# A change to a kernel

A Trainium2 kernel in raw Bass. Each change is traced through the code before it is run; then its result is given, and at the end why.

## The inputs

From the reference program:

~~~python
kernel_name = 'mk_recurrent_d1_jaxref_r8_870a1b'
~~~

The reference program's inputs, by name, type and shape:

~~~text
L0_attn_x: float32 [16, 256, 128]
L0_attn_w_q: float32 [128, 128]
L0_attn_w_k: float32 [8, 128]
L0_attn_w_v: float32 [8, 128]
L0_attn_w_out: float32 [128, 128]
L0_attn_softmax_scale: float32 [1]
L0_ffn_norm_scale: float32 [128]
L0_ffn_gate_w: float32 [128, 8]
L0_ffn_gate_b: float32 [8]
L0_ffn_mlp1_w: float32 [8, 128, 512]
L0_ffn_mlp1_b: float32 [8, 512]
L0_ffn_mlp2_w: float32 [8, 256, 128]
L0_ffn_mlp2_b: float32 [8, 128]
~~~

## The kernel

This version passes the check below. Parts that the changes do not touch are left out, as marked.

~~~python
# ... lines 1 to 4 stand in the diff
from concourse.alu_op_type import AluOpType as ALU
ACT = mybir.ActivationFunctionType
F32 = mybir.dt.float32
BF16 = mybir.dt.bfloat16
I32 = mybir.dt.int32
AX = mybir.AxisListType.X
P = 128
B, S, D = 16, 256, 128
HEADS = 16
DK = D // HEADS
TOKENS = B * S
TILES = TOKENS // P
# ... lines 17 to 31 stand in the diff
    return bass.AP(ap.tensor, ap.offset, dims[:at] + [[0, times]] + dims[at:])
def await_ge(eng, semaphore, value, passed):
    eng.wait_ge(semaphore, value)
    if not isinstance(value, int):
        eng.sem_inc(passed, 1)
def build(nc, x, wq, w24, wout, nscale, gate_b, w1, b1, w2, b2, scale, out):
    ctx = ExitStack()
    with ctx:
        def sb(name, shape, dt=F32):
            return ctx.enter_context(nc.sbuf_tensor(name, shape, dt))
# ... lines 42 to 56 stand in the diff
        ns_col = sb("ns_col", [P, 1])
# ... lines 58 to 76 stand in the diff
        lnb = sb("lnb", [P, 8, TILES])
# ... lines 78 to 99 left out
        rs = sb("rs", [P, 10, TILES])
# ... lines 101 to 135 stand in the diff
        ex_bank = [ps[:, 0, :], ps[:, 1, :], ps[:, 5, :]]
        mx_bank = [ps[:, 2, :], ps[:, 3, :], ps[:, 6, :]]
        BANKS = ((0, 1, 2, 0, 1, 2, 0, 1), (2, 0, 1, 2, 0, 1, 2, 1))
        pv_bank = ps[:, 4, :]
# ... lines 140 to 158 stand in the diff
        x_in = [m[f"x_in{i}"] for i in range(4)]
# ... lines 160 to 169 left out
        def attention(eng, step):
# ... lines 171 to 175 left out
            for u in range(UNITS - 4, UNITS):
                step(u, u)
# ... lines 178 to 192 stand in the diff
            xv = x.rearrange("(t p) d -> p t d", p=P)
# ... lines 194 to 201 stand in the diff
            ):
                sp.dma_start(dst, src).then_inc(m["w_in"], 16)
            def load_q(u, n, g, gn):
                await_ge(sp, q_w[gn % 2], 32 * (g // 2) + 32, m["sp_passed"])
# ... lines 206 to 217 left out
            await_ge(sp, m["kst_sb"], 1, m["sp_passed"])
            await_ge(sp, m["v_ok"], 1, m["sp_passed"])
            load_k(k_max[:, 0, :], 0, km_in[0])
            load_k(k_max[:, 1, :], 1, km_in[1])
# ... lines 222 to 240 stand in the diff
                if -1 <= n <= UNITS - 2:
                    await_ge(sp, m["mT_sb"], u + 2, m["sp_passed"])
# ... lines 243 to 262 left out
            for u in range(-1, 8):
                turn(u, u)
                if u >= 0:
# ... lines 266 to 301 stand in the diff
                sp.dma_start(yb[:, g, :, :], yv[:, 4 * g:4 * g + 4, :]).then_inc(yb_in[g], 16)
# ... lines 303 to 310 left out
        def _(pool):
            gp = nc.gpsimd
            count = [0]
            def link(ins):
                count[0] += 1
                ins.then_inc(m["prow"], 1)
                await_ge(pool, m["prow"], count[0], m["pool_passed"])
            link(gp.memset(ones_f[:, :], 1.0))
            link(gp.affine_select(out=ident[:, :], in_=ones_f[:, :], compare_op=ALU.is_equal, fill=0.0, base=0,
                                  pattern=[[-1, P]], channel_multiplier=1))
            gp.tensor_copy(ident_b[:, :], ident[:, :]).then_inc(m["ident_ok"], 1)
            link(gp.memset(k_rows[:, :, KROWS:P], 0.0))
            gp.memset(k_rows[:, :, MROW:MROW + 3], 1.0).then_inc(m["krow_in"], 1)
# ... lines 324 to 343 stand in the diff
                gp.memset(pow8[:, i:i + 1], float(8 ** i))
            gp.memset(scan[:, :, :], 0.0).then_inc(m["const_in"], 1)
            def split_q(g, n):
# ... lines 347 to 356 left out
                await_ge(pool, m["qpart"], 4 * g + 3, m["pool_passed"])
                gp.tensor_tensor(q_parts[:, r, 2, :], q_rest[:, r, :], q_parts[:, r, 1, :],
                                 ALU.subtract).then_inc(m["qpart"], 1)
                await_ge(pool, m["qpart"], 4 * g + 4, m["pool_passed"])
# ... lines 361 to 367 stand in the diff
                if n >= 2:
                    await_ge(pool, scat[r], 32 * ((t - r) // 2), m["pool_passed"])
                gp.tensor_copy(r_col[:, r, :], lnb[:, 1, bass.ds(t, 1)]).then_inc(m["pool_row"], 1)
                gp.tensor_tensor(t_raw[:, r, :], xn_all[:, bass.ds(t, 1), :].rearrange("p a d -> p (a d)"),
# ... lines 372 to 380 stand in the diff
                await_ge(pool, m["pool_row"], done + PER, m["pool_passed"])
                for k in range(TOPK):
                    gp.indirect_dma_start(out=sorted_dram, out_offset=bass.IndirectOffsetOnAxis(ap=pos_st[:, r, k:k + 1], axis=0),
                                          in_=row_st[:, r, k, :], in_offset=None).then_inc(scat[r], 16)
            split_q(0, 0)
            split_q(1, 1)
            with pool.Fori(1, GROUPS // 2) as it:
# ... lines 388 to 394 stand in the diff
            with pool.Fori(1, GROUPS - 1) as it:
                for r in range(4):
# ... lines 397 to 434 stand in the diff
                    if g >= 2:
# ... lines 436 to 442 left out
        def _(act):
            sc = nc.scalar
# ... lines 445 to 494 left out
            def step(u, n):
                if 0 <= n < UNITS:
                    between(u, n)
                    for k in range(CH):
                        act.wait_ge(m["exp_ps"], CH * u + k + 1)
                        if k == 0 and n >= 2:
                            act.wait_ge(m["pv_ok"], u - 1)
                        sc.activation(probs[:, n % 2, k, :], ex_bank[BANKS[n % 2][k]], ACT.Exp).then_inc(m["exp_ok"], 1)
                        if k == EVAC_S_AT:
                            evac_s(u, n)
                        if k == EVAC_M_AT and n <= UNITS - 2:
                            evac_m(u, n)
                        if k == EVAC_ON_AT:
                            evac_on(u, n)
                else:
                    if n == -2:
                        evac_kst(2)
                        evac_kst(3)
                        evac_roots()
                    evac_s(u, n)
                    between(u, n)
                    if -1 <= n <= UNITS - 2:
                        evac_m(u, n)
                    if n == -1:
                        choice_exp()
                    evac_on(u, n)
# ... lines 521 to 536 left out
            def evac_s(u, n):
                if n % 2 == 0 and 0 <= n - 4 < UNITS:
                    act.wait_ge(m["s_ps"], (u - 2) // 2)
                    if n == 4:
                        act.wait_ge(m["route_ok"], 1)
# ... lines 542 to 575 stand in the diff
        @block.tensor
        def _(pe):
            te = nc.tensor
            pe.wait_ge(m["ident_ok"], 1)
            def turn_keys(i):
                pe.wait_ge(m["krow_ok"], i // 2 + 1)
                for t in range(8):
                    last = te.transpose(key_bank[i].bitcast(BF16)[:, t * P:(t + 1) * P],
                                        k_rows[:, 8 * i + t, :], ident_b[:, :])
                last.then_inc(m["kst_ps"], 1)
            for g in range(GROUPS + 1):
                if g < GROUPS:
# ... lines 588 to 590 left out
                    for t in range(4):
                        last = te.transpose(ps[:, g % 2, t * P:(t + 1) * P], xn_all[:, 4 * g + t, :], ident[:, :])
# ... lines 593 to 692 left out
            def step(u, n):
                for k in range(CH):
                    if 0 <= n < UNITS:
                        scores_exp(u, n, k)
                    if n + 2 < UNITS:
                        scores_max(u + 2, n + 2, k)
                    if n == -2 and k == 4:
                        turn_keys(2)
                        turn_keys(3)
                    if k == PROJECT_AT:
                        project(u, n)
                    if k == TURN_O_AT:
                        turn_o(u, n)
                    if k == 2 and n == 1:
                        ranks()
                    if k == TURN_M_AT:
                        turn_m(u, n)
                    if k == TURN_ON_AT:
                        turn_on(u, n)
# ... lines 712 to 773 stand in the diff
            count = [0]
            def link(ins):
                count[0] += 1
                ins.then_inc(m["dve"], 1)
                dve.wait_ge(m["dve"], count[0])
            def statistics(h):
                dve.wait_ge(x_in[h], 16)
                for t in range(QT * h, QT * h + QT):
                    last = ve.bn_stats(st6[:, t, :], x_all[:, t, :])
                last.then_inc(m["stat"], 1)
                dve.wait_ge(m["stat"], 2 * h + 1)
                for t in range(QT * h, QT * h + QT):
                    last = ve.bn_aggr(mv[:, t, :], st6[:, t, :])
# ... lines 787 to 814 left out
            ve.tensor_scalar(w24_sb[:, 0:E], w24_sb[:, 0:E], ns_col[:, 0:1], None, ALU.mult).then_inc(m["w24_ok"], 1)
# ... lines 816 to 822 left out
            def second_half():
# ... lines 824 to 826 left out
                ve.tensor_scalar(lnb[:, 4, :], lnb[:, 7, :], EPS, None, ALU.add).then_inc(m["ms_ok"], 1)
                dve.wait_ge(m["w_in"], 16 * N_W)
# ... lines 829 to 834 stand in the diff
            def over_e(col):
                return replicated(col, E, 2)
            def over_t(row):
                return replicated(row, TILES, 1)
            def mark(ins):
                count[0] += 1
                ins.then_inc(m["dve"], 1)
            def best_two():
# ... lines 843 to 873 left out
                ve.tensor_tensor(oh_b[:, :], rt[:, 4, :], rt[:, 8, :], ALU.add).then_inc(m["oh_ok"], 1)
                dve.wait_ge(m["e_exp"], 1)
                mark(ve.tensor_scalar(rs[:, 6, :], rs[:, 5, :], 1.0, None, ALU.add))
# ... lines 877 to 884 stand in the diff
                rank = t3(1)
# ... lines 886 to 898 left out
                counts = scan[:, src, pad + (TILES - 1) * E:]
                mark(ve.tensor_tensor(t3(9), incl, tot, ALU.subtract))
                yield
                mark(ve.tensor_tensor(t3(10), t3(9), rank, ALU.add))
# ... lines 903 to 909 stand in the diff
                for i, d in enumerate((1, 2, 4)):
                    mark(ve.tensor_tensor(nt[:, i + 1, 8:16], nt[:, i, 8:16], nt[:, i, 8 - d:16 - d], ALU.add))
# ... lines 912 to 918 stand in the diff
                for k, oh in enumerate((4, 8)):
                    mark(ve.tensor_tensor(t3(9), t3(oh), t3(11), ALU.mult))
                    yield
# ... lines 922 to 941 stand in the diff
                return next(part, True)
# ... lines 943 to 988 left out
            def step(u, n):
# ... lines 990 to 1008 left out
                else:
                    if n == UNITS - 2:
                        split_m(u + 1, n + 1, 1)
                        split_m(u + 1, n + 1, 2)
# ... lines 1013 to 1043 stand in the diff
                if choice == 0 and on_pool(g):
# ... lines 1045 to 1067 left out
def kernel(L0_attn_x, L0_attn_w_q, L0_attn_w_k, L0_attn_w_v, L0_attn_w_out, L0_attn_softmax_scale,
# ... lines 1069 to 1080 left out
    a["wout"] = np.ascontiguousarray(wo.reshape(D, D).T)
# ... lines 1082 to 1089 stand in the diff
    a["scale"] = np.ascontiguousarray(L0_attn_softmax_scale)
# ... lines 1091 to 1097 left out
~~~

## The check

Each version is built for the chip and then run in the instruction-level simulator with its race detector on. The run must end, and the outputs must be finite and agree with the reference within bounds. A version can fail by a data race, a semaphore race, a deadlock, NaN or inf, wrong values, a read of memory that it has not written, or a refusal by the build. The simulator fills memory that was never written with NaN and refuses most reads of bytes that still belong to an earlier tile.

## Change 1, to the kernel above

~~~diff
--- before.py
+++ after.py
@@ -1,4 +1,5 @@
 from contextlib import ExitStack
+import math
 import numpy as np
 import concourse.bass as bass
 from concourse import mybir
@@ -17,15 +18,20 @@
 GROUPS = TILES // 4
 E, INNER, TOPK = 8, 256, 2
 LIMIT, ALPHA, EPS = 7.0, 1.702, 1e-5
+GLU_TOP = ALPHA * LIMIT / (1.0 + math.exp(-ALPHA * LIMIT))
 UNITS = 2 * B
 HU = HEADS // 2
 UCOLS = HU * S
 CH = 8
 KROWS = 9 * DK
 MROW = 96
-SORTED = TOPK * TOKENS // P + E
-PAIRS = SORTED // 2
-ROW = D + 4
+ROWS = 2 * P
+BLOCKS = TOPK * TOKENS // ROWS + E
+SORTED = 2 * BLOCKS
+ROW = D + 2
+W_SLOTS, X_SLOTS, Y_SLOTS, HID = 3, 8, 4, 3
+PAD_TILES = 2 * Y_SLOTS
+STEPS = TOKENS // ROWS
 BIG = 3.0e38
 def replicated(ap, times, at):
     dims = [list(d) for d in ap.ap]
@@ -42,15 +48,19 @@
         def sem(name):
             return ctx.enter_context(nc.semaphore(name))
         q_dram = nc.dram_tensor("q_dram", [B, 3, P, S], BF16, kind="Internal").ap()
-        bias_dram = nc.dram_tensor("bias_dram", [3, E * 2 * INNER + E * D], BF16, kind="Internal").ap()
+        bias_dram = nc.dram_tensor("bias_dram", [3, E * D], BF16, kind="Internal").ap()
         sorted_dram = nc.dram_tensor("sorted_dram", [SORTED * P, ROW], F32, kind="Internal").ap()
-        y_dram = nc.dram_tensor("y_dram", [TOPK * TOKENS + SORTED * P, D], F32, kind="Internal").ap()
+        y_dram = nc.dram_tensor("y_dram", [TOPK * TOKENS + PAD_TILES * P, D], F32, kind="Internal").ap()
         x_all = sb("x_all", [P, TILES, D])
         xn_all = sb("xn_all", [P, TILES, D])
         s_all = sb("s_all", [P, TILES, D])
-        w1_sb = sb("w1_sb", [P, E * 2 * INNER])
+        w1_st = sb("w1_st", [P, W_SLOTS, 2 * INNER])
+        b1_in = sb("b1_in", [P, E, 4])
+        b1_col = sb("b1_col", [P, E, 4])
+        b1_st = sb("b1_st", [P, W_SLOTS, 4])
+        scratch = sb("scratch", [P, 1672])
         w2_sb = sb("w2_sb", [P, E * 2 * D])
-        bias_rows = sb("bias_rows", [3, E * 2 * INNER + E * D], BF16)
+        bias_rows = sb("bias_rows", [P, E * D], BF16)
         wq_sb = sb("wq_sb", [P, D])
         wout_sb = sb("wout_sb", [P, D])
         w24_sb = sb("w24_sb", [P, 24])
@@ -58,19 +68,20 @@
         ns_row = sb("ns_row", [P, D])
         gb_row = sb("gb_row", [P, E])
         sc_col = sb("sc_col", [P, 1])
-        bias_in = sb("bias_in", [P, 40])
-        bias_rest = sb("bias_rest", [P, 2, 40])
-        bias_parts = sb("bias_parts", [P, 3, 40], BF16)
+        bias_in = sb("bias_in", [P, E])
+        bias_rest = sb("bias_rest", [P, 2, E])
+        bias_parts = sb("bias_parts", [P, 3, E], BF16)
         ident = sb("ident", [P, P])
         ident_b = sb("ident_b", [P, P], BF16)
         before = sb("before", [P, P], BF16)
         ones_b = sb("ones_b", [P, P], BF16)
         ones_f = sb("ones_f", [P, P])
         rev8 = sb("rev8", [P, E])
-        steps128 = sb("steps128", [P, TILES])
-        tile_no = sb("tile_no", [P, SORTED])
-        meta = sb("meta", [P, TILES, TOPK, 2])
-        pad_row = sb("pad_row", [P, ROW])
+        steps = sb("steps", [P, STEPS])
+        block_no = sb("block_no", [P, BLOCKS])
+        dest = sb("dest", [P, TILES, TOPK], I32)
+        weight = sb("weight", [P, TILES, TOPK])
+        pad_row = sb("pad_row", [P, PAD_TILES, ROW])
         root1 = sb("root1", [P, 1])
         st6 = sb("st6", [P, TILES, 6])
         mv = sb("mv", [P, TILES, 2])
@@ -101,35 +112,30 @@
         oh_b = sb("oh_b", [P, TILES * E], BF16)
         nt = sb("nt", [P, 6, 16])
         pos_i = sb("pos_i", [P, TILES, TOPK], I32)
-        eid_f = sb("eid_f", [P, SORTED + 16])
+        eid_f = sb("eid_f", [P, BLOCKS])
         pow8 = sb("pow8", [P, 8])
-        eid_p = sb("eid_p", [P, 10, 8])
-        eid_s = sb("eid_s", [P, 2, 10])
-        eid_i = sb("eid_i", [1, 2, 10], I32)
+        eid_p = sb("eid_p", [P, BLOCKS // 8, 8])
+        eid_s = sb("eid_s", [P, BLOCKS // 8])
+        eid_i = sb("eid_i", [1, BLOCKS // 8], I32)
         pf = probs[:, :, :, :].rearrange("p a b c -> p (a b c)")
         rt = s_all[:, 8:TILES, :].rearrange("p (i t) d -> p i (t d)", t=2)
-        scan = w1_sb[:, 0:768].rearrange("p (i c) -> p i c", i=2)
-        cmp_n = w1_sb[:, 768:1024].rearrange("p (e t) -> p e t", e=E)
-        cmp_t = w1_sb[:, 1024:1600].rearrange("p (t e) -> p t e", e=E)
-        cmp_s = w1_sb[:, 1600:1672]
+        scan = scratch[:, 0:768].rearrange("p (i c) -> p i c", i=2)
+        cmp_n = scratch[:, 768:768 + E * STEPS].rearrange("p (e t) -> p e t", e=E)
+        cmp_t = scratch[:, 1024:1024 + BLOCKS * E].rearrange("p (t e) -> p t e", e=E)
+        cmp_s = scratch[:, 1600:1600 + BLOCKS]
         k_rest = pf[:, 4672:5184].rearrange("p (i t d) -> p i t d", i=2, d=DK)
         k_rows = pf[:, 5184:7232].bitcast(BF16).rearrange("p (t c) -> p t c", c=P)
         t_raw = sb("t_raw", [P, 2, D])
         r_col = sb("r_col", [P, 2, 1])
         pos_st = sb("pos_st", [P, 2, TOPK], I32)
         row_st = sb("row_st", [P, 2, TOPK, ROW])
-        xs = sb("xs", [P, 4, 2, ROW])
-        xT = pf[:, 0:512].rearrange("p (a c) -> p a c", a=2)
-        glu = pf[:, 512:1536].rearrange("p (a c) -> p a c", a=2)
-        lin = pf[:, 1536:2560].rearrange("p (a c) -> p a c", a=2)
-        th = pf[:, 2560:3584].rearrange("p (a c) -> p a c", a=2)
-        gt = pf[:, 3584:4608].rearrange("p (a c) -> p a c", a=2)
-        hid = pf[:, 4608:5632].rearrange("p (a c) -> p a c", a=2)
-        hT = pf[:, 5632:6144]
-        ys = pf[:, 6144:7168].rearrange("p (a t c) -> p a t c", a=4, t=2)
-        pad_at = sb("pad_at", [P, 4, 2])
-        p_st = sb("p_st", [P, 4, 2])
-        dest_i = sb("dest_i", [P, 4, 2], I32)
+        xs = sb("xs", [P, X_SLOTS, 2, ROW])
+        xT = sb("xT", [P, 2, ROWS])
+        glu = pf[:, 0:1024].rearrange("p (a c) -> p a c", a=2)
+        lin = pf[:, 1024:2048].rearrange("p (a c) -> p a c", a=2)
+        top = pf[:, 2048:3072].rearrange("p (a c) -> p a c", a=2)
+        hid = pf[:, 3072:4608].rearrange("p (a c n) -> p a c n", a=HID, c=2)
+        ys = sb("ys", [P, Y_SLOTS, 2, D])
         yb = q_all[:, :].rearrange("p (a t c) -> p a t c", a=4, t=4)
         fb = qs[:, :, :].rearrange("p i c -> p (i c)").bitcast(F32).rearrange("p (a t d) -> p a t d", a=8, t=4)
         ps = ctx.enter_context(nc.psum_tensor("ps", [P, 8, 512], F32))
@@ -140,19 +146,21 @@
         key_bank = [ps[:, 6, :], ps[:, 7, :], pv_bank, ex_bank[2]]
         onT_ps, s_ps = ps[:, 7, 0:S], ps[:, 7, 0:2 * D]
         mT_ps = ps[:, 7, S:S + S // 2].bitcast(BF16)[0:3 * HU, :]
-        names = """x_in0 x_in1 x_in2 x_in3 wp_in w_in w2_in w1_in w24_ok pad_in ident_ok krow_in const_in stat var_ok std_ok ms_ok rms_ok xn_ok xT_ps xT_sb q_ps q_sb kv_ps kv_sb
+        names = """x_in0 x_in1 x_in2 x_in3 wp_in w_in w2_in w24_ok pad_in ident_ok krow_in const_in stat var_ok std_ok ms_ok rms_ok xn_ok xT_ps xT_sb q_ps q_sb kv_ps kv_sb
             krow_ok kst_ps kst_sb v_ok bias_ok bias_w bias_r dve ones_in
             qpart q_w0 q_w1 qs_in0 qs_in1 qs_in2 qs_in3 km_in0 km_in1 ke_in0 ke_in1 v_in0 v_in1
             max_ps max_ok mpart mT_ps mT_sb m_in0 m_in1 exp_ps exp_ok pv_ok oT_sb oT_ps inv_ok on_ok onT_ps onT_sb
             s_ps s_ok oh_ok rank_ps rank_sb e_ok e_exp route_ok prow pool_row scat0 scat1
-            xs_in0 xs_in1 xs_in2 xs_in3 xsT_ps xsT_sb h_ps g_ok l_ok th_ok gt_ok hid_ok hT_ps hT_sb y_ps y_ok dest_ok p_ok y_out0 y_out1 y_out2 y_out3
+            xs_in0 xs_in1 xs_in2 xs_in3 xs_in4 xs_in5 xs_in6 xs_in7 w_st0 w_st1 w_st2 xsT_ps xsT_sb h_ps glu_ok lin_ok top_ok hid_ok y_ps y_ok
+            b1_ok rows_ok y_out0 y_out1 y_out2 y_out3
             yb_in0 yb_in1 yb_in2 yb_in3 f_ok fth_ok fy_ok fp_ok silu_ok so_ok o_ok out_done pool_passed sp_passed pe_passed""".split()
         m = {n: sem(n) for n in names}
         q_w = [m["q_w0"], m["q_w1"]]
         qs_in = [m[f"qs_in{i}"] for i in range(4)]
         km_in, ke_in, v_in = ([m[f"{n}_in{i}"] for i in range(2)] for n in ("km", "ke", "v"))
         m_in = [m["m_in0"], m["m_in1"]]
-        xs_in = [m[f"xs_in{i}"] for i in range(4)]
+        xs_in = [m[f"xs_in{i}"] for i in range(X_SLOTS)]
+        w_st = [m[f"w_st{i}"] for i in range(W_SLOTS)]
         yb_in = [m[f"yb_in{i}"] for i in range(4)]
         scat = [m["scat0"], m["scat1"]]
         y_out = [m[f"y_out{i}"] for i in range(4)]
@@ -178,15 +186,14 @@
         def last_and_first(attend, expert):
             for i in range(3):
                 attend(UNITS + i, UNITS + i)
-                expert(i - 1, i - 1)
-        def experts(eng, step):
-            for q in range(2, 8):
-                step(q, q)
-            with eng.Fori(2, PAIRS // 4 - 1) as it:
-                for r in range(4):
-                    step(4 * it + r, 8 + r)
-            for q in range(PAIRS - 4, PAIRS + 2):
-                step(q, q)
+                expert(i - 1)
+        def experts(step):
+            for q in range(2, BLOCKS + 2):
+                step(q)
+        def packed_experts(eng):
+            return [eng.value_load(eid_i[0:1, i:i + 1], min_val=0, max_val=8 ** 8 - 1) for i in range(BLOCKS // 8)]
+        def expert_of(eng, words, q):
+            return eng.snap((words[q // 8] >> (3 * (q % 8))) & (E - 1))
         block = ctx.enter_context(nc.Block())
         @block.sync
         def _(sp):
@@ -194,8 +201,8 @@
             for h in range(4):
                 sp.dma_start(x_all[:, QT * h:QT * h + QT, :], xv[:, QT * h:QT * h + QT, :]).then_inc(x_in[h], 16)
             for dst, src in (
-                (bias_in[:, 0:32], b1.rearrange("(p c) -> p c", p=P)),
-                (bias_in[:, 32:40], b2.rearrange("(p c) -> p c", p=P)),
+                (b1_in[:, :, :], b1),
+                (bias_in[:, :], b2.rearrange("(p c) -> p c", p=P)),
                 (ns_row[:, :], nscale.rearrange("(a d) -> a d", a=1).to_broadcast([P, D])),
                 (gb_row[:, :], gate_b.rearrange("(a d) -> a d", a=1).to_broadcast([P, E])),
                 (wout_sb[:, :], wout),
@@ -222,19 +229,14 @@
             load_k(k_exp[:, 0, :], 0, ke_in[0])
             load_v(0, 0)
             def load_early(n):
-                if n < 4:
+                if n < 2:
                     if n == 0:
                         sp.wait_ge(m["const_in"], 1)
-                    at = n * SORTED // 4
-                    sp.dma_start(sorted_dram.rearrange("(t p) c -> p t c", p=P)[:, at:at + SORTED // 4, :],
-                                 replicated(pad_row[:, :], SORTED // 4, 1)).then_inc(m["pad_in"], 16)
-                else:
-                    if n == 4:
-                        sp.dma_start(w2_sb[:, :], w2).then_inc(m["w2_in"], 16)
-                        sp.wait_ge(m["route_ok"], 1)
-                    at = (n - 4) * E * 2 * INNER // 4
-                    sp.dma_start(w1_sb[:, at:at + E * 2 * INNER // 4], w1[:, at:at + E * 2 * INNER // 4]
-                                 ).then_inc(m["w1_in"], 16)
+                    half = BLOCKS // Y_SLOTS // 2
+                    sp.dma_start(sorted_dram.rearrange("(a p t) c -> p a (t c)", p=P, t=PAD_TILES)[:, half * n:half * n + half, :],
+                                 replicated(pad_row[:, :, :].rearrange("p t c -> p (t c)"), half, 1)).then_inc(m["pad_in"], 16)
+                elif n == 4:
+                    sp.dma_start(w2_sb[:, :], w2).then_inc(m["w2_in"], 16)
             def turn(u, n):
                 if n >= 0:
                     loads(u, n)
@@ -266,36 +268,49 @@
                     load_early(u)
                 if u == -1:
                     sp.wait_ge(m["bias_ok"], 1)
-                    n1 = E * 2 * INNER
-                    sp.dma_start(bias_dram[:, 0:n1].rearrange("i (p c) -> p i c", p=P),
-                                 bias_parts[:, :, 0:32]).then_inc(m["bias_w"], 16)
-                    sp.dma_start(bias_dram[:, n1:].rearrange("i (p c) -> p i c", p=P),
-                                 bias_parts[:, :, 32:40]).then_inc(m["bias_w"], 16)
+                    sp.dma_start(bias_dram.rearrange("i (p c) -> p i c", p=P), bias_parts[:, :, :]).then_inc(m["bias_w"], 16)
                 if u == 3:
-                    sp.wait_ge(m["bias_w"], 32)
-                    sp.dma_start(bias_rows[:, :], bias_dram).then_inc(m["bias_r"], 16)
+                    sp.wait_ge(m["bias_w"], 16)
+                    sp.wait_ge(m["rows_ok"], 1)
+                    sp.dma_start(bias_rows[0:3, :], bias_dram).then_inc(m["bias_r"], 16)
             with sp.Fori(1, 3) as it:
                 for r in range(8):
                     turn(8 * it + r, 8 + r)
             for u in range(24, UNITS):
                 turn(u, u)
-            await_ge(sp, scat[0], 8 * TOPK * TILES, m["sp_passed"])
-            await_ge(sp, scat[1], 8 * TOPK * TILES, m["sp_passed"])
-            def load_sorted(q, n):
-                if n >= 4:
-                    await_ge(sp, m["xsT_ps"], q - 3, m["sp_passed"])
-                    await_ge(sp, m["p_ok"], q - 3, m["sp_passed"])
-                    await_ge(sp, m["dest_ok"], 3 * (q - 3), m["sp_passed"])
-                sp.dma_start(xs[:, n % 4, :, :],
-                             sorted_dram[bass.ds(q * 2 * P, 2 * P), :].rearrange("(t p) c -> p t c", p=P)
-                             ).then_inc(xs_in[n % 4], 16)
+            def load_weights(q):
+                s = q % W_SLOTS
+                if q >= W_SLOTS:
+                    sp.wait_ge(m["h_ps"], 2 * (q - W_SLOTS) + 2)
+                    sp.wait_ge(m["glu_ok"], 2 * (q - W_SLOTS) + 2)
+                    sp.wait_ge(m["lin_ok"], 2 * (q - W_SLOTS) + 2)
+                e = expert_of(sp, words, q)
+                sp.dma_start(w1_st[:, s, :], w1[bass.ds(e, 1)].rearrange("a p c -> p (a c)")).then_inc(w_st[s], 16)
+                sp.dma_start(b1_st[:, s, :], b1_col[:, bass.ds(e, 1), :].rearrange("p a c -> p (a c)")).then_inc(w_st[s], 16)
+            def load_sorted(q):
+                if q >= X_SLOTS:
+                    o = q - X_SLOTS
+                    sp.wait_ge(m["xsT_ps"], o + 1)
+                    sp.wait_ge(m["y_ok"], 2 * o + 2)
+                    sp.wait_ge(y_out[o % Y_SLOTS], 32 * (o // Y_SLOTS) + 32)
+                sp.dma_start(xs[:, q % X_SLOTS, :, :],
+                             sorted_dram[q * ROWS:(q + 1) * ROWS, :].rearrange("(p t) c -> p t c", p=P)
+                             ).then_inc(xs_in[q % X_SLOTS], 16)
+            sp.wait_ge(m["route_ok"], 1)
+            sp.wait_ge(m["b1_ok"], 2)
+            words = packed_experts(sp)
+            for q in range(W_SLOTS):
+                load_weights(q)
+            sp.wait_ge(scat[0], 16 * TOPK * TILES // 2)
+            sp.wait_ge(scat[1], 16 * TOPK * TILES // 2)
             for q in range(4):
-                load_sorted(q, q)
-            with sp.Fori(1, PAIRS // 4) as it:
-                for r in range(4):
-                    load_sorted(4 * it + r, 4 + r)
+                load_sorted(q)
+            for q in range(W_SLOTS, BLOCKS):
+                if q + 1 < BLOCKS:
+                    load_sorted(q + 1)
+                load_weights(q)
             for r in range(4):
-                await_ge(sp, y_out[r], 4 * SORTED, m["sp_passed"])
+                sp.wait_ge(y_out[r], 16 * SORTED // Y_SLOTS)
             yv = y_dram[0:TOPK * TOKENS, :].rearrange("(t p k) d -> p t (k d)", p=P, k=TOPK)
             ov = out.rearrange("(t p) d -> p t d", p=P)
             for g in range(4):
@@ -324,20 +339,19 @@
             link(gp.memset(v_all[:, :, :], 0.0))
             gp.memset(v_all[:, :, DK:DK + 1], 1.0).then_inc(m["krow_in"], 1)
             gp.memset(qs[:, :, :].bitcast(F32), 0.0).then_inc(m["ones_in"], 1)
-            link(gp.memset(pad_row[:, :], 0.0))
-            link(gp.memset(pad_row[:, D + 2:D + 3], float(P)))
-            gp.iota(pad_row[:, D:D + 1], pattern=[[0, 1]], base=TOPK * TOKENS, channel_multiplier=1,
-                    allow_small_or_imprecise_dtypes=True).then_inc(m["const_in"], 1)
+            link(gp.memset(pad_row[:, :, :], 0.0))
+            gp.iota(pad_row[:, :, D:D + 1].bitcast(I32).rearrange("p t a -> p (t a)"), pattern=[[1, PAD_TILES]], base=TOPK * TOKENS,
+                    channel_multiplier=PAD_TILES).then_inc(m["const_in"], 1)
+            gp.memset(bias_rows[:, :].bitcast(F32), 0.0).then_inc(m["rows_ok"], 1)
             gp.memset(ones_b[:, :], 1.0)
             gp.affine_select(out=before[:, :], in_=ones_f[:, :], compare_op=ALU.is_gt, fill=0.0, base=0,
                              pattern=[[1, P]], channel_multiplier=-1)
             gp.iota(rev8[:, :], pattern=[[-1, E]], base=E, channel_multiplier=0, allow_small_or_imprecise_dtypes=True)
-            gp.iota(steps128[:, :], pattern=[[P, TILES]], base=0, channel_multiplier=0,
+            gp.iota(steps[:, :], pattern=[[ROWS, STEPS]], base=0, channel_multiplier=0,
                     allow_small_or_imprecise_dtypes=True)
-            gp.iota(tile_no[:, :], pattern=[[1, SORTED]], base=0, channel_multiplier=0,
+            gp.iota(block_no[:, :], pattern=[[1, BLOCKS]], base=0, channel_multiplier=0,
                     allow_small_or_imprecise_dtypes=True)
-            gp.iota(meta[:, :, :, 0], pattern=[[TOPK * P, TILES], [1, TOPK]], base=0, channel_multiplier=TOPK,
-                    allow_small_or_imprecise_dtypes=True)
+            gp.iota(dest[:, :, :], pattern=[[TOPK * P, TILES], [1, TOPK]], base=0, channel_multiplier=TOPK)
             gp.memset(row_st[:, :, :, :], 0.0)
             gp.memset(eid_f[:, :], 0.0)
             for i in range(8):
@@ -361,7 +375,7 @@
                 for b in range(2):
                     gp.dma_start(q_dram[bass.ds(2 * g + b, 1)].rearrange("a i p s -> p (a i) s"),
                                  q_parts[:, r, :, b * S:(b + 1) * S]).then_inc(q_w[r], 16)
-            PER = 6
+            PER = 7
             def scatter(t, n):
                 r = n % 2
                 done = PER * t
@@ -372,9 +386,11 @@
                                  ns_row[:, :], ALU.mult).then_inc(m["pool_row"], 1)
                 gp.tensor_copy(pos_st[:, r, :], pos_i[:, bass.ds(t, 1), :].rearrange("p a k -> p (a k)")
                                ).then_inc(m["pool_row"], 1)
-                gp.tensor_copy(row_st[:, r, :, D:D + 2], meta[:, bass.ds(t, 1), :, :].rearrange("p a k c -> p (a k) c")
-                               ).then_inc(m["pool_row"], 1)
-                await_ge(pool, m["pool_row"], done + 4, m["pool_passed"])
+                gp.tensor_copy(row_st[:, r, :, D:D + 1].bitcast(I32).rearrange("p k a -> p (k a)"),
+                               dest[:, bass.ds(t, 1), :].rearrange("p a k -> p (a k)")).then_inc(m["pool_row"], 1)
+                gp.tensor_copy(row_st[:, r, :, D + 1:D + 2].rearrange("p k a -> p (k a)"),
+                               weight[:, bass.ds(t, 1), :].rearrange("p a k -> p (a k)")).then_inc(m["pool_row"], 1)
+                await_ge(pool, m["pool_row"], done + 5, m["pool_passed"])
                 for k in range(TOPK):
                     gp.tensor_scalar(row_st[:, r, k, 0:D], t_raw[:, r, :], r_col[:, r, :], 1.0,
                                      ALU.mult, ALU.mult).then_inc(m["pool_row"], 1)
@@ -388,7 +404,7 @@
                 for h in range(2):
                     split_q(2 * it + h, 2 + h)
             await_ge(pool, m["route_ok"], 1, m["pool_passed"])
-            await_ge(pool, m["pad_in"], 64, m["pool_passed"])
+            await_ge(pool, m["pad_in"], 32, m["pool_passed"])
             await_ge(pool, m["w_in"], 16 * N_W, m["pool_passed"])
             for t in range(4):
                 scatter(t, t)
@@ -397,38 +413,14 @@
                     scatter(4 * it + r, 4 + r)
             for t in range(TILES - 4, TILES):
                 scatter(t, t)
-            def prepare(q, n):
-                r = n % 4
-                await_ge(pool, xs_in[r], 16 * ((q - r) // 4) + 16, m["pool_passed"])
-                if n >= 4:
-                    await_ge(pool, y_out[r], 32 * ((q - r) // 4), m["pool_passed"])
-                gp.tensor_tensor(pad_at[:, r, :], xs[:, r, :, D + 2], tile_no[:, bass.ds(2 * q, 2)], ALU.mult
-                                 ).then_inc(m["dest_ok"], 1)
-                await_ge(pool, m["dest_ok"], 3 * q + 1, m["pool_passed"])
-                gp.tensor_tensor(pad_at[:, r, :], xs[:, r, :, D], pad_at[:, r, :], ALU.add).then_inc(m["dest_ok"], 1)
-                await_ge(pool, m["dest_ok"], 3 * q + 2, m["pool_passed"])
-                if n >= 4:
-                    await_ge(pool, m["y_ok"], 2 * (q - 3), m["pool_passed"])
-                gp.tensor_copy(p_st[:, r, :], xs[:, r, :, D + 1]).then_inc(m["p_ok"], 1)
-                gp.tensor_copy(dest_i[:, r, :], pad_at[:, r, :]).then_inc(m["dest_ok"], 1)
-                await_ge(pool, m["dest_ok"], 3 * q + 3, m["pool_passed"])
-            def send(q, n):
-                r = n % 4
-                await_ge(pool, m["y_ok"], 2 * q + 2, m["pool_passed"])
+            for q in range(BLOCKS):
+                r = q % Y_SLOTS
+                pool.wait_ge(xs_in[q % X_SLOTS], 16 * (q // X_SLOTS) + 16)
+                pool.wait_ge(m["y_ok"], 2 * q + 2)
+                at = xs[:, q % X_SLOTS, :, D:D + 1].bitcast(I32)
                 for t in range(2):
-                    gp.indirect_dma_start(out=y_dram, out_offset=bass.IndirectOffsetOnAxis(ap=dest_i[:, r, t:t + 1], axis=0),
+                    gp.indirect_dma_start(out=y_dram, out_offset=bass.IndirectOffsetOnAxis(ap=at[:, t, :], axis=0),
                                           in_=ys[:, r, t, :], in_offset=None).then_inc(y_out[r], 16)
-            for q in range(2):
-                prepare(q, q)
-            for q in range(2):
-                send(q, q)
-                prepare(q + 2, q + 2)
-            with pool.Fori(1, PAIRS // 4) as it:
-                for r in range(4):
-                    send(4 * it + r - 2, 2 + r)
-                    prepare(4 * it + r, 4 + r)
-            for q in range(PAIRS - 2, PAIRS):
-                send(q, q)
             for g in range(GROUPS):
                 if on_pool(g + 2):
                     pool.wait_ge(yb_in[(g + 2) % 4], 16 * ((g + 2) // 4) + 16)
@@ -542,34 +534,34 @@
                     sc.activation(s_all[:, bass.ds(u - 4, 2), :], s_ps.rearrange("p (t d) -> p t d", t=2),
                                   ACT.Copy, scale=0.5).then_inc(m["s_ok"], 1)
             attention(act, step)
-            def expert(q, n):
-                if 0 <= n - 2 < PAIRS:
-                    act.wait_ge(m["hT_ps"], q - 1)
-                    if n - 2 >= 1:
-                        act.wait_ge(m["y_ps"], q - 2)
-                    sc.activation(hT, ps[:, 5, :], ACT.Copy, scale=0.5).then_inc(m["hT_sb"], 1)
-                if 0 <= n + 1 < PAIRS:
+            def expert(q):
+                if 0 <= q < BLOCKS:
+                    s = q % W_SLOTS
+                    act.wait_ge(w_st[s], 32 * (q // W_SLOTS) + 32)
+                    act.wait_ge(m["h_ps"], 2 * q + 1)
+                    if q == 0:
+                        act.wait_ge(m["pv_ok"], UNITS - 1)
+                    if q >= 2:
+                        act.wait_ge(m["top_ok"], q - 1)
+                    for c in range(2):
+                        sc.activation(glu[:, q % 2, c * ROWS:(c + 1) * ROWS], ps[:, 2 * (q % 2), c * ROWS:(c + 1) * ROWS],
+                                      ACT.Silu, bias=b1_st[:, s, c:c + 1], scale=ALPHA).then_inc(m["glu_ok"], 1)
+                if 0 <= q + 1 < BLOCKS:
+                    r = (q + 1) % 2
                     act.wait_ge(m["xsT_ps"], q + 2)
-                    if n == -1:
-                        act.wait_ge(m["pv_ok"], UNITS - 1)
-                    if n + 1 >= 2:
-                        act.wait_ge(m["h_ps"], q)
-                    sc.activation(xT[:, (n + 1) % 2, :], ps[:, 6, 0:256], ACT.Copy).then_inc(m["xsT_sb"], 1)
-                if 0 <= n < PAIRS:
-                    act.wait_ge(m["g_ok"], q + 1)
-                    if n >= 2:
-                        act.wait_ge(m["gt_ok"], q - 1)
-                    sc.activation(th[:, n % 2, :], glu[:, n % 2, :], ACT.Tanh, scale=ALPHA / 2).then_inc(m["th_ok"], 1)
-                if 0 <= n - 2 < PAIRS:
-                    act.wait_ge(m["y_ps"], q - 1)
-                    act.wait_ge(m["p_ok"], q - 1)
-                    if n - 2 >= 4:
-                        act.wait_ge(y_out[(n - 2) % 4], 32 * ((q - 2 - (n - 2) % 4) // 4))
+                    if q + 1 >= 2:
+                        act.wait_ge(m["h_ps"], 2 * (q - 1) + 2)
+                    sc.activation(xT[:, r, :], ps[:, 6, r * ROWS:(r + 1) * ROWS], ACT.Copy).then_inc(m["xsT_sb"], 1)
+                v = q - 2
+                if 0 <= v < BLOCKS:
+                    act.wait_ge(m["y_ps"], v + 1)
+                    if v >= Y_SLOTS:
+                        act.wait_ge(y_out[v % Y_SLOTS], 32 * (v // Y_SLOTS))
                     for t in range(2):
-                        sc.activation(ys[:, (n - 2) % 4, t, :], ps[:, 4, t * D:(t + 1) * D], ACT.Identity,
-                                      scale=p_st[:, (n - 2) % 4, t:t + 1]).then_inc(m["y_ok"], 1)
+                        sc.activation(ys[:, v % Y_SLOTS, t, :], ps[:, 5, (v % 2) * ROWS + t * D:(v % 2) * ROWS + (t + 1) * D],
+                                      ACT.Identity, scale=xs[:, v % X_SLOTS, t, D + 1:D + 2]).then_inc(m["y_ok"], 1)
             last_and_first(step, expert)
-            experts(act, expert)
+            experts(expert)
             for g in range(GROUPS):
                 act.wait_ge(m["f_ok"], g + 1)
                 sc.activation(fb[:, 4 + g % 4, :, :], f_of(g), ACT.Tanh, scale=0.5).then_inc(m["fth_ok"], 1)
@@ -712,62 +704,53 @@
                     if k in VALUES_AT and 0 <= n - 1 < UNITS:
                         values(u - 1, n - 1, VALUES_AT.index(k))
             attention(pe, step)
-            packed = [None, None]
-            def expert(q, n):
-                if n == -1:
+            words = []
+            def expert(q):
+                if q == -1:
                     pe.wait_ge(m["max_ok"], CH * UNITS)
-                if n == 0:
+                if q == 0:
                     pe.wait_ge(m["exp_ok"], CH * UNITS)
                     pe.wait_ge(m["bias_r"], 16)
-                    pe.wait_ge(m["w1_in"], 64)
+                    pe.wait_ge(m["rows_ok"], 1)
                     pe.wait_ge(m["w2_in"], 16)
-                if n == 2:
-                    pe.wait_ge(m["on_ok"], 2 * UNITS)
-                if n >= 0 and n % 4 == 0:
+                    words.extend(packed_experts(pe))
+                if 0 <= q < BLOCKS:
+                    s, r = q % W_SLOTS, q % 2
+                    if q >= 2:
+                        pe.wait_ge(m["glu_ok"], 2 * (q - 2) + 2)
+                        pe.wait_ge(m["lin_ok"], 2 * (q - 2) + 2)
+                    pe.wait_ge(w_st[s], 32 * (q // W_SLOTS) + 32)
+                    pe.wait_ge(m["xsT_sb"], q + 1)
                     for h in range(2):
-                        if h == 1 or n < PAIRS:
-                            packed[h] = pe.value_load(eid_i[0:1, h, bass.ds((q - n % 4) // 4, 1)],
-                                                      min_val=0, max_val=8 ** 8 - 1)
-                if 0 <= n - 2 < PAIRS:
-                    r = n % 2
-                    pe.wait_ge(m["hid_ok"], q - 1)
-                    if n - 2 >= 1:
-                        pe.wait_ge(m["hT_sb"], q - 2)
-                    for i in range(4):
-                        last = te.transpose(ps[:, 5, i * P:(i + 1) * P], hid[:, r, i * P:(i + 1) * P], ident[:, :])
-                    last.then_inc(m["hT_ps"], 1)
-                if 0 <= n + 1 < PAIRS:
-                    pe.wait_ge(xs_in[(n + 1) % 4], 16 * ((q + 1 - (n + 1) % 4) // 4) + 16)
-                    if n + 1 >= 1:
-                        pe.wait_ge(m["xsT_sb"], q + 1)
+                        for c in range(2):
+                            last = te.matmul(ps[:, 2 * r + h, c * ROWS:(c + 1) * ROWS],
+                                             w1_st[:, s, (2 * h + c) * P:(2 * h + c + 1) * P], xT[:, r, :],
+                                             start=True, stop=True)
+                        last.then_inc(m["h_ps"], 1)
+                if 0 <= q + 1 < BLOCKS:
+                    r = (q + 1) % 2
+                    pe.wait_ge(xs_in[(q + 1) % X_SLOTS], 16 * ((q + 1) // X_SLOTS) + 16)
+                    if q + 1 >= 2:
+                        pe.wait_ge(m["xsT_sb"], q)
                     for t in range(2):
-                        last = te.transpose(ps[:, 6, t * P:(t + 1) * P], xs[:, (n + 1) % 4, t, 0:D], ident[:, :])
+                        last = te.transpose(ps[:, 6, r * ROWS + t * P:r * ROWS + (t + 1) * P],
+                                            xs[:, (q + 1) % X_SLOTS, t, 0:D], ident[:, :])
                     last.then_inc(m["xsT_ps"], 1)
-                if 0 <= n < PAIRS:
-                    if n >= 2:
-                        pe.wait_ge(m["l_ok"], q - 1)
-                    await_ge(pe, m["xsT_sb"], q + 1, m["pe_passed"])
+                v = q - 2
+                if 0 <= v < BLOCKS:
+                    pe.wait_ge(m["hid_ok"], v + 1)
+                    if v >= 2:
+                        pe.wait_ge(m["y_ok"], 2 * (v - 2) + 2)
+                    e = expert_of(pe, words, v)
                     for t in range(2):
-                        e = pe.snap((packed[0] >> (3 * (2 * (n % 4) + t))) & (E - 1))
-                        bank = ps[:, 2 * (n % 2) + t, :]
-                        te.matmul(bank, ones_b[0:3, :], bias_rows[:, bass.ds(e * 2 * INNER, 2 * INNER)], start=True, stop=False)
-                        last = te.matmul(bank, xT[:, n % 2, t * P:(t + 1) * P], w1_sb[:, bass.ds(e * 2 * INNER, 2 * INNER)],
-                                         start=False, stop=True)
-                    last.then_inc(m["h_ps"], 1)
-                if 0 <= n - 2 < PAIRS:
-                    if n - 2 >= 1:
-                        pe.wait_ge(m["y_ok"], 2 * (q - 2))
-                    await_ge(pe, m["hT_sb"], q - 1, m["pe_passed"])
-                    for t in range(2):
-                        e = pe.snap((packed[1] >> (3 * (2 * (n % 4) + t))) & (E - 1))
-                        yt = ps[:, 4, t * D:(t + 1) * D]
-                        te.matmul(yt, ones_b[0:3, :], bias_rows[:, bass.ds(e * D + E * 2 * INNER, D)], start=True, stop=False)
+                        yt = ps[:, 5, (v % 2) * ROWS + t * D:(v % 2) * ROWS + (t + 1) * D]
+                        te.matmul(yt, ones_b[:, :], bias_rows[:, bass.ds(e * D, D)], start=True, stop=False)
                         for c in range(2):
-                            last = te.matmul(yt, hT[:, (2 * t + c) * P:(2 * t + c + 1) * P],
+                            last = te.matmul(yt, hid[:, v % HID, c, t * P:(t + 1) * P],
                                              w2_sb[:, bass.ds(e * 2 * D + c * D, D)], start=False, stop=(c == 1))
                     last.then_inc(m["y_ps"], 1)
             last_and_first(step, expert)
-            experts(pe, expert)
+            experts(expert)
         @block.vector
         def _(dve):
             ve = nc.vector
@@ -829,6 +812,8 @@
                 link(ve.tensor_copy(bias_parts[:, 0, :], bias_in[:, :]))
                 link(ve.tensor_tensor(bias_rest[:, 0, :], bias_in[:, :], bias_parts[:, 0, :], ALU.subtract))
                 link(ve.tensor_copy(bias_parts[:, 1, :], bias_rest[:, 0, :]))
+                ve.tensor_scalar(b1_col[:, :, 0:2], b1_in[:, :, 0:2], ALPHA, None, ALU.mult).then_inc(m["b1_ok"], 1)
+                ve.tensor_scalar(b1_col[:, :, 2:4], b1_in[:, :, 2:4], 1.0, None, ALU.add).then_inc(m["b1_ok"], 1)
                 ve.tensor_tensor(bias_parts[:, 2, :], bias_rest[:, 0, :], bias_parts[:, 1, :], ALU.subtract).then_inc(m["bias_ok"], 1)
             def t3(i):
                 return rt[:, i, :].rearrange("p (t e) -> p t e", e=E)
@@ -877,8 +862,8 @@
                 yield
                 mark(ve.reciprocal(rs[:, 7, :], rs[:, 6, :]))
                 yield
-                ve.tensor_copy(meta[:, :, 0, 1], rs[:, 7, :])
-                ve.tensor_tensor(meta[:, :, 1, 1], rs[:, 7, :], rs[:, 5, :], ALU.mult)
+                ve.tensor_copy(weight[:, :, 0], rs[:, 7, :])
+                ve.tensor_tensor(weight[:, :, 1], rs[:, 7, :], rs[:, 5, :], ALU.mult)
             def sorted_places():
                 pad = 16 * E
                 tot = t3(0)
@@ -903,7 +888,7 @@
                 yield
                 mark(ve.memset(nt[:, :, :], 0.0))
                 yield
-                mark(ve.tensor_tensor(cmp_n[:, :, :], replicated(counts, TILES, 2), replicated(steps128[:, :], E, 1), ALU.is_gt))
+                mark(ve.tensor_tensor(cmp_n[:, :, :], replicated(counts, STEPS, 2), replicated(steps[:, :], E, 1), ALU.is_gt))
                 yield
                 mark(ve.tensor_reduce(nt[:, 0, 8:16], cmp_n[:, :, :], AX, ALU.add))
                 yield
@@ -912,7 +897,7 @@
                     yield
                 mark(ve.tensor_tensor(nt[:, 4, 8:16], nt[:, 3, 8:16], nt[:, 0, 8:16], ALU.subtract))
                 yield
-                mark(ve.tensor_scalar(nt[:, 5, 8:16], nt[:, 4, 8:16], float(P), None, ALU.mult))
+                mark(ve.tensor_scalar(nt[:, 5, 8:16], nt[:, 4, 8:16], float(ROWS), None, ALU.mult))
                 yield
                 mark(ve.tensor_tensor(t3(11), t3(10), over_t(nt[:, 5, 8:16]), ALU.add))
                 yield
@@ -922,20 +907,19 @@
                     mark(ve.tensor_reduce(rs[:, 8 + k, :], t3(9), AX, ALU.add))
                     yield
                     ve.tensor_copy(pos_i[:, :, k], rs[:, 8 + k, :])
-                mark(ve.tensor_tensor(cmp_t[:, :, :], replicated(tile_no[:, :], E, 2),
-                                      replicated(nt[:, 3, 8:16], SORTED, 1), ALU.is_ge))
+                mark(ve.tensor_tensor(cmp_t[:, :, :], replicated(block_no[:, :], E, 2),
+                                      replicated(nt[:, 3, 8:16], BLOCKS, 1), ALU.is_ge))
                 yield
                 mark(ve.tensor_reduce(cmp_s[:, :], cmp_t[:, :, :], AX, ALU.add))
                 yield
-                mark(ve.tensor_scalar(eid_f[:, 4:4 + SORTED], cmp_s[:, :], float(E - 1), None, ALU.min))
-                yield
-                for h, at in enumerate((4, 0)):
-                    tiles8 = eid_f[:, at:at + 80].rearrange("p (i j) -> p i j", j=8)
-                    mark(ve.tensor_tensor(eid_p[:, :, :], tiles8, replicated(pow8[:, :], 10, 1), ALU.mult))
-                    yield
-                    mark(ve.tensor_reduce(eid_s[:, h, :], eid_p[:, :, :], AX, ALU.add))
-                    yield
-                ve.tensor_copy(eid_i[:, :, :], eid_s[0:1, :, :]).then_inc(m["route_ok"], 1)
+                mark(ve.tensor_scalar(eid_f[:, :], cmp_s[:, :], float(E - 1), None, ALU.min))
+                yield
+                mark(ve.tensor_tensor(eid_p[:, :, :], eid_f[:, :].rearrange("p (i j) -> p i j", j=8),
+                                      replicated(pow8[:, :], BLOCKS // 8, 1), ALU.mult))
+                yield
+                mark(ve.tensor_reduce(eid_s[:, :], eid_p[:, :, :], AX, ALU.add))
+                yield
+                ve.tensor_copy(eid_i[:, :], eid_s[0:1, :]).then_inc(m["route_ok"], 1)
             routing = [best_two(), sorted_places()]
             def advance(part):
                 dve.wait_ge(m["dve"], count[0])
@@ -1013,31 +997,31 @@
                     normalise(u, n, 0)
                     normalise(u, n, 1)
             attention(dve, step)
-            def expert(q, n):
-                if not 0 <= n < PAIRS:
+            def expert(q):
+                if not 0 <= q < BLOCKS:
                     return
-                r = n % 2
-                hb = ps[:, 2 * r:2 * r + 2, :]
-                g3 = glu[:, r, :].rearrange("p (t c) -> p t c", t=2)
-                l3 = lin[:, r, :].rearrange("p (t c) -> p t c", t=2)
-                dve.wait_ge(m["h_ps"], q + 1)
-                if n == 0:
+                r, s = q % 2, q % W_SLOTS
+                dve.wait_ge(w_st[s], 32 * (q // W_SLOTS) + 32)
+                dve.wait_ge(m["h_ps"], 2 * q + 2)
+                if q == 0:
+                    dve.wait_ge(m["pv_ok"], UNITS - 1)
+                if q == 2:
                     dve.wait_ge(m["pv_ok"], UNITS)
-                if n >= 2:
-                    dve.wait_ge(m["gt_ok"], q - 1)
+                if q >= 2:
                     dve.wait_ge(m["hid_ok"], q - 1)
-                ve.tensor_scalar(g3, hb[:, :, 0:INNER], LIMIT, None, ALU.min).then_inc(m["g_ok"], 1)
-                ve.tensor_scalar(l3, hb[:, :, INNER:], LIMIT, -LIMIT, ALU.min, ALU.max).then_inc(m["l_ok"], 1)
-                dve.wait_ge(m["g_ok"], q + 1)
-                dve.wait_ge(m["th_ok"], q + 1)
-                ve.scalar_tensor_tensor(gt[:, r, :], th[:, r, :], 1.0, glu[:, r, :], ALU.add, ALU.mult).then_inc(m["gt_ok"], 1)
-                dve.wait_ge(m["gt_ok"], q + 1)
-                dve.wait_ge(m["l_ok"], q + 1)
-                if n >= 2:
-                    dve.wait_ge(m["hT_ps"], q - 1)
-                ve.scalar_tensor_tensor(hid[:, r, :], lin[:, r, :], 1.0, gt[:, r, :], ALU.add, ALU.mult).then_inc(m["hid_ok"], 1)
+                for c in range(2):
+                    ve.tensor_scalar(lin[:, r, c * ROWS:(c + 1) * ROWS], ps[:, 2 * r + 1, c * ROWS:(c + 1) * ROWS],
+                                     b1_st[:, s, 2 + c:3 + c], 1.0 + LIMIT, ALU.add, ALU.min).then_inc(m["lin_ok"], 1)
+                dve.wait_ge(m["glu_ok"], 2 * q + 2)
+                ve.tensor_scalar(top[:, r, :], glu[:, r, :], GLU_TOP, 1.0 / ALPHA, ALU.min, ALU.mult).then_inc(m["top_ok"], 1)
+                dve.wait_ge(m["top_ok"], q + 1)
+                dve.wait_ge(m["lin_ok"], 2 * q + 2)
+                if q >= HID:
+                    dve.wait_ge(m["y_ps"], q - HID + 1)
+                ve.scalar_tensor_tensor(hid[:, q % HID, :, :].rearrange("p c n -> p (c n)"), lin[:, r, :], 1.0 - LIMIT, top[:, r, :],
+                                        ALU.max, ALU.mult).then_inc(m["hid_ok"], 1)
             last_and_first(step, expert)
-            experts(dve, expert)
+            experts(expert)
             dve.wait_ge(m["s_ok"], B)
             def add_up(g, choice):
                 f = f_of(g)
@@ -1082,8 +1066,8 @@
     a["nscale"] = np.ascontiguousarray(L0_ffn_norm_scale)
     a["gate_b"] = np.ascontiguousarray(L0_ffn_gate_b)
     w1 = np.asarray(L0_ffn_mlp1_w).reshape(E, D, INNER, 2)
-    a["w1"] = np.ascontiguousarray(w1.transpose(1, 0, 3, 2).reshape(D, E * 2 * INNER))
-    a["b1"] = np.ascontiguousarray(np.asarray(L0_ffn_mlp1_b).reshape(E, INNER, 2).transpose(0, 2, 1).reshape(-1))
+    a["w1"] = np.ascontiguousarray(w1.transpose(0, 1, 3, 2).reshape(E, D, 2 * INNER))
+    a["b1"] = np.ascontiguousarray(np.asarray(L0_ffn_mlp1_b).reshape(E, 2, P, 2).transpose(2, 0, 3, 1).reshape(P, E, 4))
     w2 = np.asarray(L0_ffn_mlp2_w).reshape(E, 2, P, D)
     a["w2"] = np.ascontiguousarray(w2.transpose(2, 0, 1, 3).reshape(P, E * 2 * D))
     a["b2"] = np.ascontiguousarray(L0_ffn_mlp2_b).reshape(-1)
~~~

### Trace

1. Hunks in order.
- Constants: ROWS=256, BLOCKS=8192/256+8=40, SORTED=80, ROW=130, PAD_TILES=8, STEPS=16.
- Buffers: `w1_sb` gives way to `w1_st` (3 slots), `b1_in/b1_col/b1_st`, `scratch`; `bias_rows` is [128,1024]; `y_dram` gets 1024 pad rows.
- `dest`, `weight`, `steps`, `block_no`, `pad_row` [P,8,130]; smaller `eid_*`.
- `xs` 8 slots; `xT`, `ys` own tensors; `glu` pf 0:1024, `lin` 1024:2048, `top` 2048:3072, `hid` 3072:4608.
- New semaphores `w_st*`, `glu_ok`, `lin_ok`, `top_ok`, `b1_ok`, `rows_ok`; expert loop unrolled.
- SP: pad fill in 2 DMAs, per-block weights, sorted loads.
- Pool: int iotas, PER=7, send takes offsets from `xs`.
- ACT: Silu from bank 2r, xT copy from half of bank 6, ys from half of bank 5.
- PE: h into banks 2r+h, transposes into half of bank 6, y into half of bank 5.
- DVE: `b1_col`, routing in blocks, lin/top/hid. Host layouts of w1 and b1.

2. Counts. The pad fill has a = 10240/(128·8) = 10 and half = 5, so two DMAs cover it; `pad_in` reaches 32, as Pool waits. Each `scat[r]` gets 16 tiles·2·16 = 512 = `16 * TOPK * TILES // 2`. Each `y_out[r]` gets 10 blocks·32 = 320 = `16 * SORTED // Y_SLOTS`. In `scatter`, five increments precede `done + 5` and two follow, making 7. `bias_w` has one DMA and a wait of 16. `w_st[s]` gets 32 per load and is waited at `32 * (q // W_SLOTS) + 32`. All agree.

3. Pad destinations. The iota writes 8192 + 8p + t, at most 9215, inside 9216 rows. A block reads rows `(p t)`, 256 consecutive ones, and the pad pattern repeats every 1024 rows, four blocks. Can blocks v and v+4 write one pad row together? ACT waits `y_out[v % Y_SLOTS]` ≥ 32(v//4) before writing `ys`, and Pool sends only after `y_ok` ≥ 2q+2, so the earlier scatter has landed.

4. First writes. `b1_col` is written before `sp.wait_ge(m["b1_ok"], 2)`. `bias_rows` is zeroed by Pool, and SP waits `rows_ok` before loading rows 0:3; the 128-row matmul with `ones_b` adds zeros for the rest. `eid_i` is read by SP after `route_ok`. PE at q=0 waits `exp_ok` ≥ 256; ACT's `evac_s` waits `route_ok` at n==4 before later exps, which orders that read. `scratch` needs 1600+40 ≤ 1672 columns. SBUF loses 16 KiB of `w1_sb` and gains about 6+6.5+4+2+4+4 KiB; the total needs lines left out.

5. Slot reuse. `load_weights(3)` waits `h_ps`, `glu_ok`, `lin_ok` ≥ 2, covering every reader of slot 0. `load_sorted(8)` waits `xsT_ps` ≥ 1, `y_ok` ≥ 2, `y_out0` ≥ 32, covering the transpose, the ACT scale read and the offsets. Can SP stall the chain? `load_sorted(q+1)` needs block q−7 finished, which depends only on earlier loads. No cycle appears.

6. h banks. PE at q writes banks 2r and 2r+1 after `glu_ok` and `lin_ok` ≥ 2(q−2)+2. ACT reads bank 2r after `h_ps` ≥ 2q+1, while PE moves on to bank 2r+1. DVE reads 2r+1 after `h_ps` ≥ 2q+2. PE at q+1 uses the other pair. These banks are kept apart.

7. Bank 6. PE at q writes columns r·256.., r=(q+1)%2, after `pe.wait_ge(m["xsT_sb"], q)`. ACT's copy of block q is the (q+1)-th increment, so this wait alone leaves the copy of block q, in the other half, open. But earlier in the same call the h part runs `pe.wait_ge(m["xsT_sb"], q + 1)`, for q = 0..39. That covers block q's copy before the transposes of q+1 issue. ACT's copy of q+1 waits `xsT_ps` ≥ q+2. Bank 6 alternates strictly.

8. Bank 5. PE at v writes `ps[:, 5, (v % 2) * ROWS + t * D: ...]` on all 128 partitions, after `hid_ok` ≥ v+1 and `pe.wait_ge(m["y_ok"], 2 * (v - 2) + 2)`. ACT raises `y_ok` twice per block, so block v brings it to 2v+2. At v=2 the wait is 2: block 0 evacuated. At v=20 it is 38: block 18. At v=39 it is 76: block 37. At v=1 there is no wait. The removed code waited `2 * (q - 2)`, the immediately preceding block. Is ACT's read of block v−1, in the other half of bank 5, ordered before PE's write of v by another line?

9. PE's other waits in call q=v+2. `xsT_sb` ≥ q+1 is the copy of block q, issued by ACT in `expert(q−1)`. In that call the order is glu(q−1), xT copy(q), then ys(q−3) = ys(v−1). So the copy precedes the ys(v−1) read and says nothing about it; it does cover ys(v−2). `glu_ok` ≥ 2(q−2)+2 is older still. `hid_ok` ≥ v+1 needs DVE's `glu_ok` ≥ 2v+2, from ACT's `expert(v)`, two calls before ys(v−1)... precisely one call before it, as ys(v−1) sits in `expert(v+1)`. `w_st` for q needs glu(q−3), and `xs_in` for q+1 needs ys(q−7). None reaches ys(v−1). Example q=3: PE passes `xsT_sb` ≥ 4, issues h(3), transposes of 4, and y(1) into columns 256:512, while ACT reads ys(0) from columns 0:256 of bank 5.

10. The Trainium skill, PSUM — Partial Sum Buffer, states that two engines on one bank and quadrant collide even at disjoint columns, and that guarding must go by bank, not address. The pair in step 9 is therefore an unordered PE write and ACT read of bank 5, at every v from 1 to 39. Nothing in the program order of any schedule links them.

11. Accumulation in bank 5. Each t group opens with `start=True` and ends before the next opens; clearing bits leaves the other half's data intact. The values are right if no collision is counted.

12. Overlap with the tail of attention. `glu` at q=0 overwrites probs slot 0 after `pv_ok` ≥ 31; slot 0 belongs to unit 30, whose values that count appears to cover. `hid` slot 2 spans pf 4096:4608, in probs slot 1, and DVE waits `pv_ok` ≥ 32 at q=2. Bank 5 is `ex_bank[2]`, released by `exp_ok` ≥ 256 at q=0. The attention lines on banks 4, 6, 7 are left out.

13. Arithmetic. silu(αg)=αg·σ(αg); min with GLU_TOP, times 1/α, gives min(g,7)·σ(α·min(g,7)), as silu rises for positive input and stays below the cap for negative. `lin` is min(h+b+1, 8), then max with −6, equal to clip(±7)+1. The old 0.5 belonged to the tanh form and goes with it. `b1` index c·128+p, columns (gate c0,c1, lin c0,c1), matches the `w1_st` chunks 2h+c. The packed word is at most 8^8−1, below 2^24, so exact. The SBUF-to-SBUF DMA with a register offset and the strided offset AP rest on builder behaviour that is not printed.

14. Weighing. Counts, first writes and arithmetic close. The one fault is bank 5: PE's y(v) write and ACT's ys(v−1) read share the bank with no wait between them, first at v=1. The forecast is a PSUM bank conflict reported as a data race; a pass needs the detector to accept disjoint columns in one bank.

Verdict before the run: it fails with a data race (chance of passing: 22 in 100).

### Result

The version failed with a data race.

~~~text
PsumBankConflict: PSUM bank conflict (core 0): Activation READ(ps) and the earlier PE WRITE(ps) both use PSUM bank 5, partitions 0-31, and nothing orders them: the earlier instruction is PE instruction #1421 and engine Activation is only synchronized with PE instructions through #1412.
Prior Instruction I-4619 :  PE Matmult out=[dt.float32@ps_set+2816:[[4096, 128], [1, 128]]] in=[dt.float32@w2_sb_set:R[PE_tmp_4617][[2048, 128], [1, 128]], dt.float32@probs_set+3840:[[8192, 128], [1, 128]]] start_tensor_calc=False stop_tensor_calc=True tile_size=(128, 128) tile_position=(0, 0) 
Current Instruction I-2864 : ACT Activation wait:S[y_ps]>=1 out=[dt.float32@ys_set:[[1024, 128], [1, 128]]] in=[dt.float32@ps_set+2560:[[4096, 128], [1, 128]], 0, dt.float32@xs_set+129:[[2080, 128], [1, 1]], 0] func=ActivationFunctionType.Identity  update:S[y_ok]++1
~~~

## Trying a fix

Steps 8 to 10 found this. The PE write at `ps_set+2816` is block 1's y in columns 256 on of bank 5; the ACT read at `ps_set+2560`, waiting `y_ps` >= 1, is block 0's `ys`. The wait two blocks back is the fault, so the preceding block's `y_ok` must be awaited.

~~~diff
--- before.py
+++ after.py
@@ -740,6 +740,6 @@
                 if 0 <= v < BLOCKS:
                     pe.wait_ge(m["hid_ok"], v + 1)
-                    if v >= 2:
-                        pe.wait_ge(m["y_ok"], 2 * (v - 2) + 2)
+                    if v >= 1:
+                        pe.wait_ge(m["y_ok"], 2 * (v - 1) + 2)
                     e = expert_of(pe, words, v)
                     for t in range(2):
~~~

Block v-1 raises `y_ok` to 2v, so PE writes bank 5 only after both reads of the preceding block. Those reads need `y_ps` >= v and an h part and transposes that PE issued in call v+1, before the new wait, so no cycle arises. No space is added. Bank 6 already alternates, and the h banks keep their waits. The remaining risk is a second fault later in the rewritten expert loop or in left-out lines. Chance of passing: 80 in 100.

The patched version passed the check.

The run confirms that the patch cures the fault; the patched version was not run on a chip. The wait now has the value of the removed `2 * (q - 2)`, and the bank needs that order. Given up is the overlap of y(v) with `ys` of block v−1, so the two halves no longer let them run together. Bank 4 for odd blocks, with the removed `on_ok` wait put back, would likely keep that overlap; this was not tried, and it rests on attention lines left out.

## Why change 1 failed

The deciding rule is in the Trainium skill, PSUM — Partial Sum Buffer: two engines on one bank and quadrant collide even at disjoint columns. Before the change y used one bank, and PE waited for `y_ok` ≥ `2 * (q - 2)`, the block just before.

A chip would be harmed whenever the two accesses overlap: by that page, status 1004 and mostly wrong reads (not run).

The trace in hindsight. The forecast before the run was right. Steps 8 to 10 decided it, naming the reported pair.

One phrase in step 9 is false, "two calls before ys(v−1)". The distance is one call, `expert(v)` to `expert(v+1)`, as that step then says itself.

The doubt in step 14 is settled: the detector refuses an unordered PE write and ACT read even at disjoint columns in one bank. Step 12's "appears to cover" was a guess, and steps 4 and 12 rested partly on attention lines left out. The patched version keeps those `pv_ok` waits, the register-offset DMA and the arithmetic of step 13, and its pass clears them in the simulator only. No second fault showed.

To carry over. When a PSUM buffer is double-buffered as two halves of one bank and the producer's wait is relaxed to two blocks back, check whether PE's write of one half is ordered against the other engine's read of the other half. A wait two blocks back suffices where the two slots lie in different banks or quadrants, or where another wait already orders the two accesses, as `xsT_sb` ≥ q+1 does for bank 6.
